# A change to a kernel

A Trainium2 kernel in raw Bass. Each change is traced through the code before it is run; then its result is given, and at the end why.

## The inputs

The reference program's inputs, by name, type and shape:

~~~text
L0_attn_x: float32 [2, 1024, 256]
L0_attn_W_qkv: float32 [8192, 256]
L0_attn_W_z: float32 [4096, 256]
L0_attn_W_b: float32 [32, 256]
L0_attn_W_a: float32 [32, 256]
L0_attn_W_out: float32 [256, 4096]
L0_attn_conv_w: float32 [8192, 4]
L0_attn_dt_bias: float32 [32]
L0_attn_A_log: float32 [32]
L0_attn_norm_w: float32 [128]
L0_ffn_gate_w: float32 [256, 64]
L0_ffn_bias: float32 [64]
L0_ffn_w_gate: float32 [64, 256, 96]
L0_ffn_w_up: float32 [64, 256, 96]
L0_ffn_w_down: float32 [64, 96, 256]
L0_ffn_ws_gate: float32 [256, 96]
L0_ffn_ws_up: float32 [256, 96]
L0_ffn_ws_down: float32 [96, 256]
~~~

## The kernel

This version passes the check below. Parts that the changes do not touch are left out, as marked.

~~~python
from contextlib import ExitStack
import concourse.bass as bass
from concourse import mybir
ALU = mybir.AluOpType
ACT = mybir.ActivationFunctionType
AX = mybir.AxisListType
F32 = mybir.dt.float32
F16 = mybir.dt.float16
U32 = mybir.dt.uint32
P = 128
B, S, H = 2, 1024, 256
KT = H // P
D = 128
NK = 16
NV = 2 * NK
C = 64
NC = S // C
# ... lines 18 to 25 left out
E = 64
TOP = 6
EG, KG = 8, 4
F = 96
CAP = 48
ROUTE_SCALE = 2.5
NTAB = 4
TOKENS = B * S
# ... lines 34 to 39 left out
def sems(ctx, nc, names):
    return {n: ctx.enter_context(nc.semaphore(n)) for n in names.split()}
def at_start(count):
    return isinstance(count, int) and count == 0
def in_register(eng, count):
    if not isinstance(count, int):
        eng.compute_val(count)
    return count
def u_half(u):
    return slice(u * C, (u + 1) * C)
class LayerNorm:
    def __init__(self, ctx, nc, name):
# ... lines 52 to 59 left out
        self.s = sems(ctx, nc, " ".join(f"{name}_{x}" for x in "averaged centred squared inverted done".split()))
# ... lines 61 to 63 left out
    def vector(self, eng, src, dst, before_group=None):
        v = self.nc.vector
        for g in range(GROUPS):
# ... lines 67 to 69 left out
            v.tensor_reduce(self.total[:, a], src[:, a], AX.X, ALU.add).then_inc(self.sem("averaged"), 1)
            eng.wait_ge(self.sem("averaged"), 2 * g + 1)
            v.tensor_scalar(self.mean[:, a], self.total[:, a], -1.0 / H, None, ALU.mult).then_inc(self.sem("averaged"), 1)
            eng.wait_ge(self.sem("averaged"), 2 * g + 2)
            v.tensor_tensor(dst[:, a], src[:, a], self.mean[:, a].unsqueeze(2).broadcast_to([P, GC, H]),
                            ALU.add).then_inc(self.sem("centred"), 1)
        for g in range(GROUPS):
            a = slice(g * GC, (g + 1) * GC)
            eng.wait_ge(self.sem("inverted"), 2 * g + 3)
            v.tensor_tensor(dst[:, a], dst[:, a], self.inv[:, a].unsqueeze(2).broadcast_to([P, GC, H]),
                            ALU.mult).then_inc(self.sem("done"), 1)
    def scalar(self, eng, dst):
        a = self.nc.scalar
        for g in range(GROUPS):
            eng.wait_ge(self.sem("centred"), g + 1)
            for c in range(g * GC, (g + 1) * GC):
                if c:
                    eng.wait_ge(self.sem("squared"), c)
                a.activation(self.squares[:], dst[:, c], ACT.Square, accum_out=self.sumsq[:, c:c + 1]).then_inc(self.sem("squared"), 1)
    def gpsimd(self, eng):
        p = self.nc.gpsimd
        p.memset(self.minus_half[:], -0.5).then_inc(self.sem("inverted"), 1)
        for g in range(GROUPS):
            a = slice(g * GC, (g + 1) * GC)
            eng.wait_ge(self.sem("squared"), (g + 1) * GC)
            p.tensor_scalar(self.var[:, a], self.sumsq[:, a], 1.0 / H, EPS_LN, ALU.mult, ALU.add).then_inc(self.sem("inverted"), 1)
            eng.wait_ge(self.sem("inverted"), 2 * g + 2)
            p.tensor_tensor(self.inv[:, a], self.var[:, a], self.minus_half[:], ALU.pow).then_inc(self.sem("inverted"), 1)
def setup(nc, io, k):
    with ExitStack() as ctx:
        def sb(name, shape, dt=F32):
            return ctx.enter_context(nc.sbuf_tensor(name, shape, dt))
        ps = [ctx.enter_context(nc.psum_tensor(f"setup_bank{i}", [P, 512], F32)) for i in range(6)]
# ... lines 103 to 114 left out
        s = sems(ctx, nc, """x_in weights_in tables_zeroed masks_cleared masks_ready turned x_copied ba_done summed row_turned
            pre_ready gate_exp gate_log gate_step gates_done hc_done sums_out rows_copied rows_exp rows_out cols_in col_exp col_step
            cols_done""")
        flat = lambda ap: ap.rearrange("p c h -> p (c h)")
        block = ctx.enter_context(nc.Block())
        @block.sync
        def _(sp):
            for b in range(B):
                sp.dma_start(k.x_tok[b * C:(b + 1) * C], io["x"][b].rearrange("(c i) h -> i c h", i=C)).then_inc(s["x_in"], 16)
            for dst, src in ((w_ba[:], io["w_ba"]), (dt_row[:], io["dt_bias"].partition_broadcast(P)),
                             (a_row[:], io["A_log"].partition_broadcast(P)), (k.half_norm_w[:], io["norm_w"])):
                sp.dma_start(dst, src).then_inc(s["weights_in"], 16)
# ... lines 127 to 132 left out
            for src, dst in ((g_hc, g_col), (beta_hc, beta_col), (last_hc, last_col)):
                for u in range(2):
                    for b in range(B):
                        sp.dma_start(dst[u_half(u), b], src[u_half(b), u].rearrange("p j c -> p (j c)")).then_inc(s["cols_in"], 16)
            sp.wait_ge(s["rows_exp"], 1)
            sp.wait_ge(s["rows_copied"], 4)
            for src, dst in ((gT, k.g_rows), (eT, k.e_rows)):
                for b in range(B):
                    sp.dma_start(dst[0:NK].rearrange("j u r b t -> (j u) r b t")[:, :, b],
                                 src[:, b].rearrange("h (r t) -> h r t", r=NB)).then_inc(s["rows_out"], 16)
                sp.dma_start(dst[NK].rearrange("u r b t -> u (r b t)"), zeros[:]).then_inc(s["rows_out"], 16)
            sp.wait_ge(s["rows_out"], 16 * 6)
            sp.wait_ge(s["tables_zeroed"], 16 * NTAB * ZPARTS)
        @block.gpsimd
        def _(pool):
# ... lines 148 to 161 left out
            g_.affine_select(out=k.ident[:], in_=k.ident[:], compare_op=ALU.not_equal, fill=1.0, base=0,
                             pattern=[[-1, P]], channel_multiplier=1)
            g_.affine_select(out=tri[:], in_=tri[:], compare_op=ALU.is_ge, fill=0.0, base=0,
                             pattern=[[1, P]], channel_multiplier=-1).then_inc(s["masks_cleared"], 1)
            steps = 2
            for u in range(2):
                h = u_half(u)
                for make in (lambda: g_.memset(halves[h, h], 1.0),
                             lambda: g_.affine_select(out=k.ident_half[h], in_=k.ident_half[h], compare_op=ALU.not_equal, fill=1.0,
                                                      base=0, pattern=[[-1, C]], channel_multiplier=1),
                             lambda: g_.affine_select(out=k.mask_l[h], in_=k.mask_l[h], compare_op=ALU.is_gt, fill=NEG, base=0,
                                                      pattern=[[-1, C]], channel_multiplier=1),
                             lambda: g_.affine_select(out=k.mask_u[h], in_=k.mask_u[h], compare_op=ALU.is_ge, fill=NEG, base=0,
                                                      pattern=[[1, C]], channel_multiplier=-1)):
# ... lines 176 to 183 left out
        def _(dve):
# ... lines 185 to 189 left out
            for i in range(2):
                a8 = slice(i * 8, (i + 1) * 8)
                v.tensor_tensor(pre[:, a8], ps[2 + i][:].rearrange("p (c h) -> p c h", c=8)[:, :, NV:],
                                dt_row[:].unsqueeze(1).broadcast_to([P, 8, NV]), ALU.add).then_inc(s["gate_step"], 1)
# ... lines 194 to 204 left out
            v.tensor_tensor(g[:], soft[:], neg_a[:].unsqueeze(1).broadcast_to([P, NC, NV]), ALU.mult).then_inc(s["gates_done"], 1)
            dve.wait_ge(s["summed"], 1)
            v.tensor_copy(flat(g_sum[:]), ps[4][:]).then_inc(s["sums_out"], 1)
            v.tensor_copy(flat(g_last[:]), ps[5][:]).then_inc(s["sums_out"], 1)
# ... lines 209 to 215 left out
            for i in range(4):
                v.tensor_copy(gT[:, :, i * 4 * C:(i + 1) * 4 * C].rearrange("h b (c i) -> h c b i", i=C),
                              ps[i][0:NV].rearrange("h (c b i) -> h c b i", c=4, b=B)).then_inc(s["rows_copied"], 1)
# ... lines 219 to 228 left out
        def _(act):
            a = nc.scalar
            ln.scalar(act, xn)
            for c in range(NC):
                act.wait_ge(s["turned"], c + 1)
                a.copy(k.xT[:, :, c], ps[c % 2][:, 0:KT * P].rearrange("p (k b i) -> p k b i", k=KT, b=B)).then_inc(s["x_copied"], 1)
# ... lines 235 to 239 left out
            a.activation(soft[:], g[:], ACT.Ln, bias=k.ones_col[:]).then_inc(s["gate_log"], 1)
            for i in range(2):
                a8 = slice(i * 8, (i + 1) * 8)
                last = a.activation(beta[:, a8], ps[2 + i][:].rearrange("p (c h) -> p c h", c=8)[:, :, 0:NV], ACT.Sigmoid)
            last.then_inc(s["gate_exp"], 1)
# ... lines 245 to 251 left out
        def _(pe):
            pe.wait_ge(s["masks_ready"], 1)
            for c in range(NC):
# ... lines 255 to 259 left out
                mm.then_inc(s["turned"], 1)
# ... lines 261 to 269 left out
            nc.tensor.matmul(ps[5][:], halves[:], flat(g[:]), start=True, stop=True).then_inc(s["summed"], 1)
# ... lines 271 to 275 left out
def delta_rule(nc, io, k, pairs):
    with ExitStack() as ctx:
        def sb(name, shape, dt=F32):
            return ctx.enter_context(nc.sbuf_tensor(name, shape, dt))
# ... lines 280 to 323 left out
        s = sems(ctx, nc, """w_in w_z_in conv_w_in w_out_in g_in e_in started
# ... lines 325 to 339 left out
        def _(sp):
            def load_projection(pair):
                src = io["w_proj"][bass.ds(pair, 1)].rearrange("o p k t c -> (o p) k t c")
                sp.dma_start(w_proj[:], src[:, :, 0:Z_]).then_inc(s["w_in"], 16)
                sp.dma_start(conv_w[:], io["conv_w"][bass.ds(pair, 1)].rearrange("o p t w -> (o p) t w")).then_inc(s["conv_w_in"], 16)
            def load_w_z(pair):
                src = io["w_proj"][bass.ds(pair, 1)].rearrange("o p k t c -> (o p) k t c")
                sp.dma_start(w_z[:], src[:, :, Z_:]).then_inc(s["w_z_in"], 16)
            def load_w_out(pair):
                sp.dma_start(w_out[:], io["w_out"][bass.ds(pair, 1)].rearrange("o p u h -> (o p) u h")).then_inc(s["w_out_in"], 16)
            def load_g(pair, rr):
                for u in range(2):
                    src = k.g_rows[bass.ds(pair, 1), u, bass.ds(rr, 1)].rearrange("o q b t -> (o q) (b t)")
                    sp.dma_start(g_blk[u_half(u)], src.broadcast_to([C, B * BLK])).then_inc(s["g_in"], 16)
            def load_e(pair, rr):
                for u in range(2):
                    src = k.e_rows[bass.ds(pair, 1), u, bass.ds(rr, 1)].rearrange("o q b t -> (o q) (b t)")
                    sp.dma_start(e_blk[:, u], src.broadcast_to([P, B * BLK])).then_inc(s["e_in"], 16)
# ... lines 358 to 367 left out
            def body(pair, rr, n):
                ahead = lambda by: (pair, rr + by) if rr_is_low(rr, by) else (pair + 1, rr + by - NB)
                if isinstance(rr, int) and rr == NB - 2:
                    sp.wait_ge(s["projected_v"], n + 2)
                    sp.wait_ge(s["conv_steps"], 12 * n + 24)
                    load_projection(pair + 1)
                if isinstance(rr, int) and rr == NB - 1:
                    sp.wait_ge(s["projected_z"], n + 1)
                    load_w_z(pair + 1)
                sp.wait_ge(s["qg_ready"], n + 2)
                load_e(*ahead(2))
                sp.wait_ge(s["diffed"], n + 3)
                load_g(*ahead(3))
                if isinstance(rr, int) and rr == NB - 1:
                    sp.wait_ge(s["y_projected"], 2 * n + 2)
                    load_w_out(pair + 1)
# ... lines 384 to 394 left out
        def _(pe):
            te = nc.tensor
# ... lines 397 to 421 left out
            def turn(m, q, p):
                pe.wait_ge(s["kqv_ready"], 2 * m + 2)
                for b in range(B):
                    te.transpose(bank[2][:, b * P:(b + 1) * P], kkq[:, q, b, p, 0:2].rearrange("p u i -> p (u i)"), k.ident[:])
                    mm = te.transpose(bank[2][:, (2 + b) * P:(3 + b) * P], vs[:, b, p].rearrange("p u i -> p (u i)"), k.ident[:])
                mm.then_inc(s["turned"], 1)
# ... lines 428 to 540 left out
            def body(pair, rr, n, odd, crossing, last):
# ... lines 542 to 590 left out
        def _(act):
# ... lines 592 to 620 left out
            def token_major(m, q, p):
                act.wait_ge(s["turned"], 2 * m + p + 1)
# ... lines 623 to 629 left out
            def take_u(m):
                act.wait_ge(s["u_turned"], m + 1)
                a.copy(UL[:, 0, :, 0], bank[4][:].rearrange("p (b x) -> p b x", b=2 * B)[:, :, 0:C]).then_inc(s["u_out"], 1)
# ... lines 633 to 642 left out
            def take_values(st):
                act.wait_ge(s["vt_done"], st + 1)
                a.copy(vt[:].rearrange("p b d -> p (b d)"), bank[7][:, 0:B * D]).then_inc(s["vt_out"], 1)
# ... lines 646 to 675 left out
            def body(pair, rr, n, odd, crossing, last):
                m, q, st = n + 1, 1 - odd, 2 * n
                token_major(m, q, 0)
                take_u(m)
                take_values(st)
                take_ul(m, 1)
                core_squares(st)
                if crossing and not last:
                    act.wait_ge(s["conv_w_in"], 16 * (pair + 2))
                take_raw(n + 2, 0)
                take_ul(m, 2)
                token_major(m, q, 1)
                core_scaled(st)
                take_ul(m, 3)
                tanh_conv(n + 2, 0)
                take_ul(m, 4)
                take_raw(n + 2, 1)
                take_values(st + 1)
                take_ul(m, 5)
                square_kq(n + 2, odd)
                core_squares(st + 1)
                core_scaled(st + 1)
                tanh_conv(n + 2, 1)
                tanh_z(n + 1)
                decays(n + 2)
            per_pair(act, body)
        @block.vector
        def _(dve):
# ... lines 704 to 711 left out
            def silu(m, i, q):
# ... lines 713 to 720 left out
                else:
                    if not at_start(m):
                        dve.wait_ge(s["turned"], 2 * m)
# ... lines 724 to 778 left out
            def add_y(st, chunk):
                dve.wait_ge(s["y_projected"], st + 1)
                y = k.y_sum[:, bass.ds(chunk, 1)].rearrange("p o h -> p (o h)")
                v.tensor_tensor(y, bank[2][:, 0:H], y, ALU.add).then_inc(s["y_added"], 1)
# ... lines 783 to 801 left out
            def body(pair, rr, n, odd, crossing, last):
                m, q, st, slot = n + 1, 1 - odd, 2 * n, 2 * odd
                make_r(st, slot)
                make_l(m, q)
                take_p(m, 2, q)
                convolve(n + 2, 0)
                convolve(n + 2, 1)
                update(st, False)
                take_p(m, 3, q)
                make_r(st + 1, slot + 1)
                silu(n + 2, 0, odd)
                take_p(m, 4, q)
                gate(st, odd, 0)
                convolve(n + 2, 2)
                take_p(m, 5, q)
                convolve(n + 2, 3)
                update(st + 1, last)
                add_y(st, 2 * rr)
                take_ssq(n + 2)
                gate(st + 1, odd, 1)
                take_p(m, 6, q)
                silu(n + 2, 1, odd)
                silu_z(n + 1, q)
                add_y(st + 1, 2 * rr + 1)
            per_pair(dve, body)
        @block.gpsimd
        def _(pool):
# ... lines 829 to 863 left out
            def scales(m, q):
# ... lines 865 to 878 left out
                scaled, loaded = in_register(pool, m + 1), in_register(pool, 32 * m + 32)
                ready()
                pool.wait_ge(s["q_steps"], scaled)
                pool.wait_ge(s["e_in"], loaded)
# ... lines 883 to 885 left out
            def decay_queries(m, q):
                pool.wait_ge(s["e_in"], 32 * m + 32)
                if not isinstance(m, int):
# ... lines 889 to 894 left out
            def first_product(m):
                pool.wait_ge(s["p_out"], 5 * m + 1)
                pool.wait_ge(s["u_out"], m + 1)
                mm = g.tensor_tensor(prod[:, 0], UL[:, 0, :, 0], k.ident_half[:].unsqueeze(1).broadcast_to([P, 2 * B, C]), ALU.add)
                mm.then_inc(s["p1_ready"], 1)
            def decay_state(st, n, slot):
# ... lines 901 to 903 left out
                g.tensor_tensor(f(state_d), f(state), s_dec[:, slot].rearrange("p b u -> p (b u)").unsqueeze(2).broadcast_to([P, 2 * B, D]),
                                ALU.mult).then_inc(s["s_decayed"], 1)
            def rms_factor(st, slot):
                pool.wait_ge(s["squares_out"], 2 * st + 2)
                g.tensor_tensor(core_ms[:], core_ss[:], q_scale2[:, slot], ALU.mult).then_inc(s["f_steps"], 1)
                first = in_register(pool, 3 * st + 1)
# ... lines 910 to 930 left out
            def body(pair, rr, n, odd, crossing, last):
                m, q, st, slot = n + 1, 1 - odd, 2 * n, 2 * odd
                decay_state(st, n, slot)
                decay_queries(m, q)
                history(n + 2, crossing and not last)
                first_product(m)
                gate_differences(n + 2)
                rms_factor(st, slot)
                decay_state(st + 1, n, slot + 1)
                rms_factor(st + 1, slot + 1)
                norms(n + 2)
                scales(n + 2, odd)
            per_pair(pool, body)
class Kept:
    def __init__(self, ctx, nc):
        def sb(name, shape):
            return ctx.enter_context(nc.sbuf_tensor(name, shape, F32))
        self.x_tok = sb("x_tok", [P, NC, H])
        self.y_sum = sb("y_sum", [P, NC, H])
        self.xT = sb("xT", [P, KT, NC, B, C])
        self.ident = sb("ident", [P, P])
        self.ident_half = sb("ident_half", [P, C])
        self.ones_col = sb("ones_col", [P, 1])
# ... lines 954 to 962 left out
        self.token_rows = nc.dram_tensor("token_rows", (TOKENS, H + E), F32, kind="Internal").ap()
        self.tables = [nc.dram_tensor(f"table{t}", (TOKENS + CAP, H), F32, kind="Internal").ap() for t in range(NTAB)]
        self.slots = ctx.enter_context(nc.sbuf_tensor("slots", [CAP, E, 2], U32))
        self.g_rows = nc.dram_tensor("g_rows", (NK + 1, 2, NB, B, BLK), F32, kind="Internal").ap()
        self.e_rows = nc.dram_tensor("e_rows", (NK + 1, 2, NB, B, BLK), F32, kind="Internal").ap()
def by_token(rows):
    return rows[0:TOKENS].rearrange("(b c i) h -> b i c h", b=B, i=C)
def route(nc, io, k):
    with ExitStack() as ctx:
        def sb(name, shape, dt=F32):
            return ctx.enter_context(nc.sbuf_tensor(name, shape, dt))
        ps = [ctx.enter_context(nc.psum_tensor(f"route_bank{i}", [P, 512], F32)) for i in range(8)]
        rows = sb("rows", [P, NC, H + E])
        hn, weights = rows[:, :, 0:H], rows[:, :, H:]
        gate_w = sb("gate_w", [P, KT, E])
        bias = sb("bias", [P, E])
        per_expert = [P, NC, E]
        scores, biased, a_, b_, c_, sel, pos = (sb(n, per_expert) for n in ("scores", "biased", "work_a", "work_b", "work_c", "sel", "pos"))
        sel16 = sb("sel16", per_expert, F16)
        per_group = [P, NC, EG]
        m1, m2, cnt, gscore, rank = (sb(n, per_group) for n in ("m1", "m2", "cnt", "gscore", "rank"))
        before = sb("before", [P, EG, EG])
        resets = sb("resets", per_expert)
        top8 = sb("top8", [P, NC, 8])
# ... lines 987 to 1003 stand in the diff
        block = ctx.enter_context(nc.Block())
        @block.sync
# ... lines 1006 to 1015 stand in the diff
            g = nc.gpsimd
            done = [0]
            def one(ins):
                ins.then_inc(s["consts"], 1)
                done[0] += 1
                pool.wait_ge(s["consts"], done[0])
            one(g.memset(tri16[:], 1.0))
            one(g.affine_select(out=tri16[:], in_=tri16[:], compare_op=ALU.is_gt, fill=0.0, base=0, pattern=[[1, P]],
                                channel_multiplier=-1))
# ... lines 1025 to 1027 left out
            one(g.memset(halves16[C:P, C:P], 1.0))
            one(g.memset(cross16[:], 0.0))
            one(g.memset(cross16[0:C, C:P], 1.0))
            one(g.memset(before[:], 1.0))
            one(g.affine_select(out=before[:], in_=before[:], compare_op=ALU.is_gt, fill=0.0, base=0, pattern=[[1, EG], [-1, EG]],
# ... lines 1033 to 1039 stand in the diff
            one(g.tensor_copy(token16[:], token_no[:]))
            one(g.iota(spare[:], pattern=[[0, 1]], base=TOKENS, channel_multiplier=1, allow_small_or_imprecise_dtypes=True))
            g.memset(earlier[:, 0:1], 0.0).then_inc(s["consts_ready"], 1)
            ln1.gpsimd(pool)
            ln2.gpsimd(pool)
        @block.scalar
        def _(act):
            a = nc.scalar
            ln1.scalar(act, hn)
            ln2.scalar(act, hn)
            for c in range(NC):
                act.wait_ge(s["turned"], c + 1)
                a.copy(k.xT[:, :, c], ps[c % 2][:, 0:KT * P].rearrange("p (k b i) -> p k b i", k=KT, b=B)).then_inc(s["copied"], 1)
            act.wait_ge(s["logits"], 1)
# ... lines 1054 to 1059 stand in the diff
            for c in range(NC):
                if c >= 2:
                    pe.wait_ge(s["copied"], c - 1)
                pe.wait_ge(ln2.sem("done"), c // GC + 1)
                for kt in range(KT):
# ... lines 1065 to 1076 stand in the diff
                r16 = rows_of(sel16[:])[:, i * 512:(i + 1) * 512]
                te.matmul(ps[4 + i][:], tri16[:], r16, start=True, stop=True)
                te.matmul(ps[6 + i][:], halves16[:], r16, start=True, stop=True)
            for c in range(NC):
                mm = te.matmul(ps[0][:, 0:E], cross16[:], sel16[:, c], start=(c == 0), stop=(c == NC - 1))
            mm.then_inc(s["counted"], 1)
# ... lines 1083 to 1096 stand in the diff
            done = [0]
            def one(ins):
# ... lines 1099 to 1111 stand in the diff
            gflat = lambda ap: ap.rearrange("p c g -> p (c g)")
            over = lambda ap: gflat(ap).unsqueeze(2).broadcast_to(wide)
            one(v.tensor_reduce(gflat(m1[:]), by_group(biased[:]), AX.X, ALU.max))
            one(v.tensor_tensor(by_group(a_[:]), by_group(biased[:]), over(m1[:]), ALU.is_equal))
            one(v.tensor_reduce(gflat(cnt[:]), by_group(a_[:]), AX.X, ALU.add))
            one(v.scalar_tensor_tensor(out=rows_of(b_[:]), in0=rows_of(a_[:]), scalar=NEG, in1=rows_of(biased[:]), op0=ALU.mult, op1=ALU.add))
            one(v.tensor_reduce(gflat(m2[:]), by_group(b_[:]), AX.X, ALU.max))
            one(v.tensor_scalar(cnt[:], cnt[:], 2.0, -2.0 * NEG, ALU.is_ge, ALU.mult))
            one(v.tensor_scalar(cnt[:], cnt[:], NEG, None, ALU.add))
# ... lines 1121 to 1126 stand in the diff
            one(v.tensor_tensor(as_pairs(a_[:]), other, own, ALU.is_gt))
            one(v.tensor_tensor(as_pairs(b_[:]), other, own, ALU.is_equal))
            one(v.tensor_tensor(b_[:], b_[:], before[:].rearrange("p g h -> p (g h)").unsqueeze(1).broadcast_to(per_expert), ALU.mult))
# ... lines 1130 to 1139 stand in the diff
            one(v.tensor_reduce(above[:], a_[:], AX.X, ALU.add))
            one(v.tensor_tensor_scan(rows_of(c_[:]), rows_of(resets[:]), rows_of(b_[:]), 0.0, ALU.mult, ALU.add))
            one(v.tensor_tensor(c_[:], c_[:], above[:].unsqueeze(2).broadcast_to(per_expert), ALU.add))
            one(v.scalar_tensor_tensor(out=rows_of(b_[:]), in0=rows_of(c_[:]), scalar=float(TOP), in1=rows_of(b_[:]), op0=ALU.is_le, op1=ALU.mult))
# ... lines 1144 to 1149 stand in the diff
            v.tensor_scalar(weights, c_[:], ROUTE_SCALE, None, ALU.mult).then_inc(s["rows_ready"], 1)
            dve.wait_ge(s["counted"], 1)
            one(v.tensor_copy(earlier[:, 0], ps[0][:, 0:E]))
            for c in range(NC):
                one(v.tensor_tensor(earlier[:, c + 1], ps[6 + c // 8][:, (c % 8) * E:(c % 8 + 1) * E], earlier[:, c], ALU.add))
            for i in range(2):
                a8 = slice(i * 8, (i + 1) * 8)
                mm = v.tensor_tensor(pos[:, a8], ps[4 + i][:].rearrange("p (c e) -> p c e", e=E), earlier[:, a8], ALU.add)
                one(mm)
            one(v.tensor_scalar(b_[:], sel[:], -2.0 * CAP, 2.0 * CAP, ALU.mult, ALU.add))
            v.tensor_tensor(place16[:], pos[:], b_[:], ALU.add).then_inc(s["ranks_ready"], 1)
            dve.wait_ge(s["ranks_ready"], 1)
# ... lines 1162 to 1174 stand in the diff
            one(v.scalar_tensor_tensor(out=k.slots[:, :, 1], in0=found[:], scalar=-1.0, in1=empty[:], op0=ALU.add, op1=ALU.add))
def experts(nc, io, k):
    with ExitStack() as ctx:
# ... lines 1178 to 1205 stand in the diff
                    sp.dma_start(w_in[:, h, t], io["w_gate_up"][bass.ds(q * NTAB + t, 1)].rearrange("o p g k f -> (o p) g k f")).then_inc(s[f"w_in_{h}"], 16)
# ... lines 1207 to 1291 stand in the diff
                        i = (g * NTAB + t) * CAP
                        for kt in range(KT):
# ... lines 1294 to 1317 stand in the diff
                act.wait_ge(s["upped"], q + 1)
                a.activation(act_g[:], ps[2 + h][0:F, 0:NTAB * CAP], ACT.Silu).then_inc(s["silued"], 1)
            per_four(act, body)
# ... lines 1321 to 1340 stand in the diff
            return ctx.enter_context(nc.sbuf_tensor(name, shape, dt))
        part = [sb(f"part{t}", [P, NC, H]) for t in range(NTAB)]
        ln = LayerNorm(ctx, nc, "ln_out")
        s = sems(ctx, nc, "paired sums out_ready stored " + " ".join(f"parts_in_{g}" for g in range(GROUPS)))
# ... lines 1345 to 1347 left out
        def _(sp):
            for g, a in enumerate(groups):
                for t in range(NTAB):
                    for b in range(B):
                        sp.dma_start(part[t][u_half(b), a], by_token(k.tables[t])[b][:, a]).then_inc(s[f"parts_in_{g}"], 16)
            for g, a in enumerate(groups):
# ... lines 1354 to 1358 left out
        def _(pool):
            for g, a in enumerate(groups):
                pool.wait_ge(s[f"parts_in_{g}"], 16 * B * NTAB)
# ... lines 1362 to 1367 left out
        def _(dve):
            v = nc.vector
            def add_parts(g):
                a = groups[g]
                dve.wait_ge(s[f"parts_in_{g}"], 16 * B * NTAB)
                v.tensor_tensor(part[1][:, a], part[1][:, a], part[0][:, a], ALU.add).then_inc(s["sums"], 1)
                dve.wait_ge(s["paired"], g + 1)
                v.tensor_tensor(k.y_sum[:, a], k.y_sum[:, a], part[2][:, a], ALU.add).then_inc(s["sums"], 1)
                dve.wait_ge(s["sums"], 3 * g + 2)
                v.tensor_tensor(k.y_sum[:, a], k.y_sum[:, a], part[1][:, a], ALU.add).then_inc(s["sums"], 1)
                dve.wait_ge(s["sums"], 3 * g + 3)
            ln.vector(dve, k.y_sum, part[0], add_parts)
            for g, a in enumerate(groups):
                dve.wait_ge(ln.sem("done"), g + 1)
                v.tensor_tensor(part[0][:, a], part[0][:, a], k.x_tok[:, a], ALU.add).then_inc(s["out_ready"], 1)
def build(nc, io, out):
    with ExitStack() as ctx:
        k = Kept(ctx, nc)
        setup(nc, io, k)
        delta_rule(nc, io, k, NK)
        route(nc, io, k)
        experts(nc, io, k)
        combine(nc, io, k, out)
def laid_out(v):
# ... lines 1392 to 1399 left out
    for pair in [*range(NK), NK - 1]:
        rows, first = tiles_of(pair)
        w_proj.append(np.stack([w[a:a + D] for w, a in zip(rows, first)]).reshape(NT, D, KT, P).transpose(3, 2, 0, 1))
        conv_w.append(np.stack([v["L0_attn_conv_w"][a:a + D] for a in first[:4]], axis=1))
        w_out.append(v["L0_attn_W_out"][:, 2 * pair * D:(2 * pair + 2) * D].reshape(H, 2, D).transpose(2, 1, 0))
    kfirst = lambda w: w.reshape(KT, P, w.shape[-1]).transpose(1, 0, 2)
    gate_up = np.stack([v["L0_ffn_w_gate"], v["L0_ffn_w_up"]], axis=1)
    return {
        "x": v["L0_attn_x"], "w_proj": np.stack(w_proj), "conv_w": np.stack(conv_w), "w_out": np.stack(w_out),
        "w_ba": np.concatenate([v["L0_attn_W_b"], v["L0_attn_W_a"]]).reshape(2 * NV, KT, P).transpose(2, 1, 0),
        "dt_bias": v["L0_attn_dt_bias"], "A_log": v["L0_attn_A_log"], "norm_w": v["L0_attn_norm_w"].reshape(D, 1),
        "gate_w": kfirst(v["L0_ffn_gate_w"]), "bias": v["L0_ffn_bias"],
        "w_gate_up": gate_up.reshape(E, 2, KT, P, F).transpose(0, 3, 1, 2, 4), "w_down": v["L0_ffn_w_down"],
        "ws_gate": kfirst(v["L0_ffn_ws_gate"]), "ws_up": kfirst(v["L0_ffn_ws_up"]), "ws_down": v["L0_ffn_ws_down"],
    }
def kernel(**inputs):
# ... lines 1416 to 1419 left out
    arrays, io = {}, {}
    for name, a in laid_out({n: np.asarray(a) for n, a in inputs.items()}).items():
        arrays[f"in_{name}"] = np.ascontiguousarray(a)
        io[name] = nc.dram_tensor(f"in_{name}", a.shape, mybir.dt.from_np(a.dtype), kind="ExternalInput").ap()
    out = nc.dram_tensor("out", (B, S, H), F32, kind="ExternalOutput").ap()
    build(nc, io, out)
    got = run_bass_kernel_spmd(nc, [arrays], core_ids=[0])
    return got.results[0]["out"]
~~~

## The check

Each version is built for the chip and then run in the instruction-level simulator with its race detector on. The run must end, and the outputs must be finite and agree with the reference within bounds. A version can fail by a data race, a semaphore race, a deadlock, NaN or inf, wrong values, a read of memory that it has not written, or a refusal by the build. The simulator fills memory that was never written with NaN and refuses most reads of bytes that still belong to an earlier tile.

## Change 1, to the kernel above

~~~diff
--- before.py
+++ after.py
@@ -987,17 +987,21 @@
         above, wsum, winv = sb("above", [P, NC]), sb("wsum", [P, NC]), sb("winv", [P, NC])
         earlier = sb("earlier", [P, NC + 1, E])
         tri16, halves16, cross16 = (sb(n, [P, P], F16) for n in ("tri16", "halves16", "cross16"))
-        slot_no = sb("slot_no", [P, CAP], F16)
+        slot_no = sb("slot_no", [P, CAP, E], F16)
         place16 = sb("place16", per_expert, F16)
-        onehot = sb("onehot", [P, 2, E, CAP], F16)
+        onehot = sb("onehot", [P, 2, CAP, E], F16)
         token_no = sb("token_no", [P, NC])
         token16 = sb("token16", [P, NC], F16)
-        found_row = sb("found_row", [1, E * CAP])
+        found_row = sb("found_row", [1, CAP * E])
         found = sb("found", [CAP, E])
         empty, spare = sb("empty", [CAP, E]), sb("spare", [CAP, 1])
+        wsg, wsu, wsd = sb("wsg", [P, KT, F]), sb("wsu", [P, KT, F]), sb("wsd", [F, H])
+        sh_g = sb("sh_g", [F, 512])
+        sh_h = sb("sh_h", [F, 2, 512])
+        NSH = 4
         ln1, ln2 = LayerNorm(ctx, nc, "ln_attn"), LayerNorm(ctx, nc, "ln_mid")
         s = sems(ctx, nc, """loaded added consts consts_ready turned copied logits scored step top_done sel_ready counted
-            ranks_ready onehot_ready matched row_out spread rows_ready rows_out """)
+            ranks_ready onehot_ready matched row_out spread rows_ready rows_out sh_up sh_silu sh_hidden sh_down sh_out """)
         rows_of = lambda ap: ap.rearrange("p c e -> p (c e)")
         by_group = lambda ap: ap.rearrange("p c (g e) -> p (c g) e", g=EG)
         wide = [P, NC * EG, E // EG]
@@ -1006,10 +1010,14 @@
         def _(sp):
             sp.dma_start(gate_w[:], io["gate_w"]).then_inc(s["loaded"], 16)
             sp.dma_start(bias[:], io["bias"].partition_broadcast(P)).then_inc(s["loaded"], 16)
+            for dst, src in ((wsg, "ws_gate"), (wsu, "ws_up"), (wsd, "ws_down")):
+                sp.dma_start(dst[:], io[src]).then_inc(s["loaded"], 16)
             sp.wait_ge(s["rows_ready"], 1)
             sp.wait_ge(ln2.sem("done"), GROUPS)
             for b in range(B):
                 sp.dma_start(by_token(k.token_rows)[b], rows[u_half(b)]).then_inc(s["rows_out"], 16)
+            sp.wait_ge(s["row_out"], 6)
+            sp.dma_start(found[:], found_row[:].rearrange("o (s e) -> o s e", e=E)).then_inc(s["spread"], 16)
             sp.wait_ge(s["rows_out"], 32)
         @block.gpsimd
         def _(pool):
@@ -1033,7 +1041,7 @@
                                 channel_multiplier=0))
             one(g.memset(resets[:], 1.0))
             one(g.memset(resets[:, :, 0:1], 0.0))
-            one(g.iota(slot_no[:], pattern=[[1, CAP]], base=0, channel_multiplier=0, allow_small_or_imprecise_dtypes=True))
+            one(g.iota(slot_no[:], pattern=[[1, CAP], [0, E]], base=0, channel_multiplier=0, allow_small_or_imprecise_dtypes=True))
             for b in range(B):
                 one(g.iota(token_no[u_half(b)], pattern=[[C, NC]], base=1 + b * S, channel_multiplier=1,
                            allow_small_or_imprecise_dtypes=True))
@@ -1054,6 +1062,15 @@
             for i in range(2):
                 mm = a.activation(scores[:, i * 8:(i + 1) * 8], ps[2 + i][:].rearrange("p (c e) -> p c e", e=E), ACT.Sigmoid)
             mm.then_inc(s["scored"], 1)
+            for q in range(NSH):
+                act.wait_ge(s["sh_up"], q + 1)
+                if q >= 1:
+                    act.wait_ge(s["sh_hidden"], q)
+                a.activation(sh_g[:], ps[4 + 2 * (q % 2)][0:F, :], ACT.Silu).then_inc(s["sh_silu"], 1)
+                for c in range(4):
+                    n = 4 * q + c
+                    act.wait_ge(s["sh_down"], n + 1)
+                    a.copy(k.y_sum[:, n], ps[n % 2][:, 0:H]).then_inc(s["sh_out"], 1)
         @block.tensor
         def _(pe):
             te = nc.tensor
@@ -1065,12 +1082,27 @@
                     mm = te.transpose(ps[c % 2][:, kt * P:(kt + 1) * P], hn[:, c, kt * P:(kt + 1) * P], k.ident[:])
                 mm.then_inc(s["turned"], 1)
             pe.wait_ge(s["copied"], NC)
-            pe.wait_ge(s["loaded"], 32)
+            pe.wait_ge(s["loaded"], 16 * 5)
             for c in range(NC):
                 for kt in range(KT):
                     mm = te.matmul(ps[2 + c // 8][:, (c % 8) * E:(c % 8 + 1) * E], k.xT[:, kt, c].rearrange("p b i -> p (b i)"),
                                    gate_w[:, kt], start=(kt == 0), stop=(kt == KT - 1))
             mm.then_inc(s["logits"], 1)
+            for q in range(NSH):
+                if q >= 2:
+                    pe.wait_ge(s["sh_hidden"], q - 1)
+                for g, w in enumerate((wsg, wsu)):
+                    for kt in range(KT):
+                        mm = te.matmul(ps[4 + 2 * (q % 2) + g][0:F, :], w[:, kt], k.xT[:, kt, 4 * q:4 * q + 4].rearrange("p c b i -> p (c b i)"),
+                                       start=(kt == 0), stop=(kt == KT - 1))
+                mm.then_inc(s["sh_up"], 1)
+                pe.wait_ge(s["sh_hidden"], q + 1)
+                for c in range(4):
+                    n = 4 * q + c
+                    if n >= 2:
+                        pe.wait_ge(s["sh_out"], n - 1)
+                    te.matmul(ps[n % 2][:, 0:H], sh_h[:, q % 2, c * P:(c + 1) * P], wsd[:], start=True, stop=True).then_inc(s["sh_down"], 1)
+            pe.wait_ge(s["sh_out"], NC)
             pe.wait_ge(s["sel_ready"], 1)
             pe.wait_ge(s["consts_ready"], 1)
             for i in range(2):
@@ -1083,14 +1115,10 @@
             pe.wait_ge(s["ranks_ready"], 1)
             for c in range(NC):
                 pe.wait_ge(s["onehot_ready"], c + 1)
-                flat = onehot[:, c % 2].rearrange("p e s -> p (e s)")
+                flat = onehot[:, c % 2].rearrange("p s e -> p (s e)")
                 for q in range(6):
                     mm = te.matmul(ps[q][0:1, :], token16[:, c:c + 1], flat[:, q * 512:(q + 1) * 512], start=(c == 0), stop=(c == NC - 1))
                 mm.then_inc(s["matched"], 1)
-            pe.wait_ge(s["row_out"], 6)
-            for e in range(E):
-                mm = te.matmul(ps[6][0:CAP, e:e + 1], found_row[:, e * CAP:(e + 1) * CAP], k.ones_col[0:1], start=True, stop=True)
-            mm.then_inc(s["spread"], 1)
         @block.vector
         def _(dve):
             v = nc.vector
@@ -1099,13 +1127,18 @@
                 ins.then_inc(s["step"], 1)
                 done[0] += 1
                 dve.wait_ge(s["step"], done[0])
+            def shared_hidden(q):
+                dve.wait_ge(s["sh_silu"], q + 1)
+                if q >= 2:
+                    dve.wait_ge(s["sh_down"], 4 * (q - 1))
+                v.tensor_tensor(sh_h[:, q % 2], ps[4 + 2 * (q % 2) + 1][0:F, :], sh_g[:], ALU.mult).then_inc(s["sh_hidden"], 1)
             ln1.vector(dve, k.y_sum, hn)
             for g in range(GROUPS):
                 a = slice(g * GC, (g + 1) * GC)
                 dve.wait_ge(ln1.sem("done"), g + 1)
                 v.tensor_tensor(k.x_tok[:, a], k.x_tok[:, a], hn[:, a], ALU.add).then_inc(s["added"], 1)
             ln2.vector(dve, k.x_tok, hn, lambda g: dve.wait_ge(s["added"], g + 1))
-            dve.wait_ge(s["loaded"], 32)
+            dve.wait_ge(s["loaded"], 16 * 5)
             dve.wait_ge(s["scored"], 1)
             dve.wait_ge(s["consts_ready"], 1)
             one(v.tensor_tensor(biased[:], scores[:], bias[:].unsqueeze(1).broadcast_to(per_expert), ALU.add))
@@ -1121,6 +1154,7 @@
             one(v.tensor_tensor(cnt[:], cnt[:], m1[:], ALU.min))
             one(v.tensor_tensor(m2[:], m2[:], cnt[:], ALU.max))
             one(v.tensor_tensor(gscore[:], m1[:], m2[:], ALU.add))
+            shared_hidden(0)
             pairs = [P, NC, EG, EG]
             as_pairs = lambda ap: ap.rearrange("p c (g h) -> p c g h", g=EG)
             other, own = gscore[:].unsqueeze(2).broadcast_to(pairs), gscore[:].unsqueeze(3).broadcast_to(pairs)
@@ -1130,10 +1164,12 @@
             one(v.tensor_tensor(a_[:], a_[:], b_[:], ALU.add))
             one(v.tensor_reduce(gflat(rank[:]), a_[:].rearrange("p c (g h) -> p (c g) h", g=EG), AX.X, ALU.add))
             one(v.tensor_scalar(rank[:], rank[:], float(KG), NEG, ALU.is_ge, ALU.mult))
+            shared_hidden(1)
             one(v.tensor_tensor(by_group(c_[:]), by_group(biased[:]), over(rank[:]), ALU.add))
             for c in range(NC):
                 v.max(out=top8[:, c], in_=c_[:, c]).then_inc(s["top_done"], 1)
             dve.wait_ge(s["top_done"], NC)
+            shared_hidden(2)
             least = top8[:, :, TOP - 1:TOP].broadcast_to(per_expert)
             one(v.tensor_tensor(a_[:], c_[:], least, ALU.is_gt))
             one(v.tensor_tensor(b_[:], c_[:], least, ALU.is_equal))
@@ -1144,6 +1180,7 @@
             one(v.tensor_tensor(sel[:], a_[:], b_[:], ALU.add))
             v.tensor_copy(sel16[:], sel[:]).then_inc(s["sel_ready"], 1)
             one(v.tensor_tensor(c_[:], scores[:], sel[:], ALU.mult))
+            shared_hidden(3)
             one(v.tensor_reduce(wsum[:], c_[:], AX.X, ALU.add))
             one(v.reciprocal(winv[:], wsum[:]))
             one(v.tensor_tensor(c_[:], c_[:], winv[:].unsqueeze(2).broadcast_to(per_expert), ALU.mult))
@@ -1162,13 +1199,11 @@
             for c in range(NC):
                 if c >= 2:
                     dve.wait_ge(s["matched"], c - 1)
-                v.tensor_tensor(onehot[:, c % 2], place16[:, c].unsqueeze(2).broadcast_to([P, E, CAP]),
-                                slot_no[:].unsqueeze(1).broadcast_to([P, E, CAP]), ALU.is_equal).then_inc(s["onehot_ready"], 1)
+                v.tensor_tensor(onehot[:, c % 2], place16[:, c].unsqueeze(1).broadcast_to([P, CAP, E]), slot_no[:], ALU.is_equal).then_inc(s["onehot_ready"], 1)
             dve.wait_ge(s["matched"], NC)
             for q in range(6):
                 v.tensor_copy(found_row[:, q * 512:(q + 1) * 512], ps[q][0:1, :]).then_inc(s["row_out"], 1)
-            dve.wait_ge(s["spread"], 1)
-            one(v.tensor_copy(found[:], ps[6][0:CAP, 0:E]))
+            dve.wait_ge(s["spread"], 16)
             one(v.tensor_scalar(k.slots[:, :, 0], found[:], -1.0, 0.0, ALU.add, ALU.max))
             one(v.tensor_scalar(spare[:], spare[:], 1.0, None, ALU.add))
             one(v.tensor_scalar(empty[:], found[:], 0.0, spare[:], ALU.is_equal, ALU.mult))
@@ -1178,28 +1213,22 @@
         def sb(name, shape, dt=F32):
             return ctx.enter_context(nc.sbuf_tensor(name, shape, dt))
         ps = [ctx.enter_context(nc.psum_tensor(f"moe_bank{i}", [P, 512], F32)) for i in range(8)]
-        wsg, wsu, wsd = sb("wsg", [P, KT, F]), sb("wsu", [P, KT, F]), sb("wsd", [F, H])
         w_in = sb("w_gate_up", [P, 2, NTAB, 2, KT, F])
         w_down = sb("w_down", [F, 2, NTAB, H])
-        at = sb("slot_rows", [CAP, 2, NTAB, 2], U32)
-        xg = sb("gathered", [CAP, 2, NTAB, H + E])
+        at = sb("slot_rows", [CAP, 4, NTAB, 2], U32)
+        xg = sb("gathered", [CAP, 4, NTAB, H + E])
         xgT = sb("gatheredT", [P, 2, NTAB, KT, CAP])
         act_g = sb("act_g", [F, NTAB * CAP])
         hidden = sb("hidden", [F, 2, NTAB * CAP])
-        scaled = sb("scaled", [CAP, 2, NTAB, H])
+        scaled = sb("scaled", [CAP, 4, NTAB, H])
         credit = sb("credit", [1, 1])
-        sh_g = sb("sh_g", [F, 2, 512])
-        sh_h = sb("sh_h", [F, 2, 512])
-        s = sems(ctx, nc, "sh_in pool_started sh_up sh_silu sh_hidden sh_down sh_out located " +
-                 "turned turn_out upped silued multiplied downed weighted w_in_0 w_in_1 gathered_0 gathered_1 " +
+        s = sems(ctx, nc, "pool_started located " +
+                 "turned turn_out upped silued multiplied downed weighted w_in_0 w_in_1 gathered_0 gathered_1 gathered_2 gathered_3 " +
                  " ".join(f"added_{t}" for t in range(NTAB)))
-        NSH = 4
-        ROUNDS = E // (2 * NTAB)
+        FOURS = E // NTAB
         block = ctx.enter_context(nc.Block())
         @block.sync
         def _(sp):
-            for dst, src in ((wsg, "ws_gate"), (wsu, "ws_up"), (wsd, "ws_down")):
-                sp.dma_start(dst[:], io[src]).then_inc(s["sh_in"], 16)
             def load(q, h):
                 four = bass.ds(q * NTAB, NTAB)
                 for t in range(NTAB):
@@ -1207,85 +1236,73 @@
                 sp.dma_start(w_down[:, h], io["w_down"][four].rearrange("e f h -> f e h")).then_inc(s[f"w_in_{h}"], 16)
             for h in range(2):
                 load(h, h)
-            with sp.Fori(0, ROUNDS - 1) as r:
+            with sp.Fori(0, FOURS // 2 - 1) as r:
                 for h in range(2):
                     sp.wait_ge(s["downed"], 2 * r + h + 1)
                     load(2 * r + 2 + h, h)
             for h in range(2):
-                sp.wait_ge(s[f"w_in_{h}"], 16 * (NTAB + 1) * ROUNDS)
+                sp.wait_ge(s[f"w_in_{h}"], 16 * (NTAB + 1) * (FOURS // 2))
         @block.gpsimd
         def _(pool):
             g = nc.gpsimd
-            def gather(q, r, h):
-                e0 = q * NTAB
-                if not isinstance(q, int):
-                    scaled_ = in_register(pool, q - 1)
-                    landed = in_register(pool, 16 * (q - 1))
+            def gather(q, w):
+                if not (isinstance(q, int) and q < 4):
+                    used = in_register(pool, q - 3)
                     pool.wait_ge(s["pool_started"], 1)
-                    pool.wait_ge(s["weighted"], scaled_)
-                    for t in range(NTAB):
-                        pool.wait_ge(s[f"added_{t}"], landed)
-                g.tensor_copy(at[:, h], k.slots[:, bass.ds(e0, NTAB)]).then_inc(s["located"], 1)
+                    pool.wait_ge(s["weighted"], used)
+                g.tensor_copy(at[:, w], k.slots[:, bass.ds(q * NTAB, NTAB)]).then_inc(s["located"], 1)
                 made = in_register(pool, q + 1)
                 pool.wait_ge(s["pool_started"], 1)
                 pool.wait_ge(s["located"], made)
                 for t in range(NTAB):
-                    g.indirect_dma_start(xg[:, h, t], None, k.token_rows, bass.IndirectOffsetOnAxis(ap=at[:, h, t, 0:1], axis=0),
-                                         bounds_check=TOKENS - 1, oob_is_err=True).then_inc(s[f"gathered_{h}"], 16)
-            def add(q, h):
+                    g.indirect_dma_start(xg[:, w, t], None, k.token_rows, bass.IndirectOffsetOnAxis(ap=at[:, w, t, 0:1], axis=0),
+                                         bounds_check=TOKENS - 1, oob_is_err=True).then_inc(s[f"gathered_{w}"], 16)
+            def add(q, w):
                 done = in_register(pool, q + 1)
-                pool.wait_ge(s["pool_started"], 1)
+                if not (isinstance(q, int) and q == 0):
+                    landed = in_register(pool, 16 * q)
+                    pool.wait_ge(s["pool_started"], 1)
+                    for t in range(NTAB):
+                        pool.wait_ge(s[f"added_{t}"], landed)
+                else:
+                    pool.wait_ge(s["pool_started"], 1)
                 pool.wait_ge(s["weighted"], done)
-                if isinstance(q, int) and q == 2 * ROUNDS - 1:
-                    for t in range(NTAB):
-                        pool.wait_ge(s[f"added_{t}"], 16 * q)
                 for t in range(NTAB):
-                    g.indirect_dma_start(k.tables[t], bass.IndirectOffsetOnAxis(ap=at[:, h, t, 1:2], axis=0), scaled[:, h, t], None,
+                    g.indirect_dma_start(k.tables[t], bass.IndirectOffsetOnAxis(ap=at[:, w, t, 1:2], axis=0), scaled[:, w, t], None,
                                          bounds_check=TOKENS + CAP - 1, oob_is_err=True, compute_op=ALU.add).then_inc(s[f"added_{t}"], 16)
             g.memset(credit[:], 0.0).then_inc(s["pool_started"], 1)
-            for h in range(2):
-                gather(h, 0, h)
-            with pool.Fori(0, ROUNDS - 1) as r:
-                for h in range(2):
-                    add(2 * r + h, h)
-                    gather(2 * r + 2 + h, r + 1, h)
-            for h in range(2):
-                add(2 * ROUNDS - 2 + h, h)
+            for q in range(3):
+                gather(q, q)
+            gather(3, 3)
+            add(0, 0)
+            with pool.Fori(1, FOURS // 4) as r:
+                for w in range(4):
+                    add(4 * r + w - 3, (w + 1) % 4)
+                    gather(4 * r + w, w)
+            for q in range(FOURS - 3, FOURS):
+                add(q, q % 4)
             for t in range(NTAB):
-                pool.wait_ge(s[f"added_{t}"], 16 * 2 * ROUNDS)
+                pool.wait_ge(s[f"added_{t}"], 16 * FOURS)
         def per_four(eng, body):
-            with eng.Fori(0, ROUNDS) as r:
+            with eng.Fori(0, FOURS // 2) as r:
                 for h in range(2):
                     body(2 * r + h, r, h)
         @block.tensor
         def _(pe):
             te = nc.tensor
-            pe.wait_ge(s["sh_in"], 48)
-            for q in range(NSH):
-                if q >= 2:
-                    pe.wait_ge(s["sh_hidden"], q - 1)
-                for g, w in enumerate((wsg, wsu)):
-                    for kt in range(KT):
-                        mm = te.matmul(ps[2 * (q % 2) + g][0:F, :], w[:, kt], k.xT[:, kt, 4 * q:4 * q + 4].rearrange("p c b i -> p (c b i)"),
-                                       start=(kt == 0), stop=(kt == KT - 1))
-                mm.then_inc(s["sh_up"], 1)
-                pe.wait_ge(s["sh_hidden"], q + 1)
-                for c in range(4):
-                    n = 4 * q + c
-                    if n >= 2:
-                        pe.wait_ge(s["sh_out"], n - 1)
-                    te.matmul(ps[4 + n % 2][:, 0:H], sh_h[:, q % 2, c * P:(c + 1) * P], wsd[:], start=True, stop=True).then_inc(s["sh_down"], 1)
-            pe.wait_ge(s["sh_out"], NC)
-            def body(q, r, h):
+            def turn(r, w):
+                h = w % 2
                 landed = in_register(pe, 16 * NTAB * (r + 1))
-                pe.wait_ge(s["sh_in"], 48)
-                pe.wait_ge(s[f"gathered_{h}"], landed)
+                pe.wait_ge(s["pool_started"], 1)
+                pe.wait_ge(s[f"gathered_{w}"], landed)
                 for t in range(NTAB):
                     for kt in range(KT):
                         i = (t * KT + kt) * CAP
-                        mm = te.transpose(ps[h][:, i:i + CAP], xg[:, h, t, kt * P:(kt + 1) * P], k.ident[0:CAP, 0:CAP])
+                        mm = te.transpose(ps[h][:, i:i + CAP], xg[:, w, t, kt * P:(kt + 1) * P], k.ident[0:CAP, 0:CAP])
                 mm.then_inc(s["turned"], 1)
-                pe.wait_ge(s[f"w_in_{h}"], 16 * (NTAB + 1) * (r + 1))
+            def body(q, r, w, last=False):
+                h, r2 = w % 2, 2 * r + w // 2
+                pe.wait_ge(s[f"w_in_{h}"], 16 * (NTAB + 1) * (r2 + 1))
                 pe.wait_ge(s["turn_out"], q + 1)
                 for g in range(2):
                     for t in range(NTAB):
@@ -1294,24 +1311,22 @@
                             mm = te.matmul(ps[2 + h][0:F, i:i + CAP], w_in[:, h, t, g, kt], xgT[:, h, t, kt],
                                            start=(kt == 0), stop=(kt == KT - 1))
                 mm.then_inc(s["upped"], 1)
+                if not last:
+                    turn(r + w // 3, (w + 1) % 4)
                 pe.wait_ge(s["multiplied"], q + 1)
                 for t in range(NTAB):
                     mm = te.matmul(ps[4 + 2 * h + t // 2][0:CAP, (t % 2) * H:(t % 2 + 1) * H], hidden[:, h, t * CAP:(t + 1) * CAP],
                                    w_down[:, h, t], start=True, stop=True)
                 mm.then_inc(s["downed"], 1)
-            per_four(pe, body)
+            turn(0, 0)
+            with pe.Fori(0, FOURS // 4 - 1) as r:
+                for w in range(4):
+                    body(4 * r + w, r, w)
+            for w in range(4):
+                body(FOURS - 4 + w, FOURS // 4 - 1, w, w == 3)
         @block.scalar
         def _(act):
             a = nc.scalar
-            for q in range(NSH):
-                act.wait_ge(s["sh_up"], q + 1)
-                if q >= 2:
-                    act.wait_ge(s["sh_hidden"], q - 1)
-                a.activation(sh_g[:, q % 2], ps[2 * (q % 2)][0:F, :], ACT.Silu).then_inc(s["sh_silu"], 1)
-                for c in range(4):
-                    n = 4 * q + c
-                    act.wait_ge(s["sh_down"], n + 1)
-                    a.copy(k.y_sum[:, n], ps[4 + n % 2][:, 0:H]).then_inc(s["sh_out"], 1)
             def body(q, r, h):
                 act.wait_ge(s["turned"], q + 1)
                 a.copy(xgT[:, h].rearrange("p t k s -> p (t k s)"), ps[h][:, 0:NTAB * KT * CAP]).then_inc(s["turn_out"], 1)
@@ -1321,20 +1336,18 @@
         @block.vector
         def _(dve):
             v = nc.vector
-            for q in range(NSH):
-                dve.wait_ge(s["sh_silu"], q + 1)
-                if q >= 2:
-                    dve.wait_ge(s["sh_down"], 4 * (q - 1))
-                v.tensor_tensor(sh_h[:, q % 2], ps[2 * (q % 2) + 1][0:F, :], sh_g[:, q % 2], ALU.mult).then_inc(s["sh_hidden"], 1)
-            def body(q, r, h):
+            def body(q, w):
+                h = w % 2
                 dve.wait_ge(s["silued"], q + 1)
                 v.tensor_tensor(hidden[:, h], ps[2 + h][0:F, NTAB * CAP:2 * NTAB * CAP], act_g[:], ALU.mult).then_inc(s["multiplied"], 1)
                 dve.wait_ge(s["downed"], q + 1)
                 for t in range(NTAB):
-                    mm = v.tensor_scalar(scaled[:, h, t], ps[4 + 2 * h + t // 2][0:CAP, (t % 2) * H:(t % 2 + 1) * H],
-                                         xg[:, h, t, bass.ds(H + q * NTAB + t, 1)], None, ALU.mult)
+                    mm = v.tensor_scalar(scaled[:, w, t], ps[4 + 2 * h + t // 2][0:CAP, (t % 2) * H:(t % 2 + 1) * H],
+                                         xg[:, w, t, bass.ds(H + q * NTAB + t, 1)], None, ALU.mult)
                 mm.then_inc(s["weighted"], 1)
-            per_four(dve, body)
+            with dve.Fori(0, FOURS // 4) as r:
+                for w in range(4):
+                    body(4 * r + w, w)
 def combine(nc, io, k, out):
     with ExitStack() as ctx:
         def sb(name, shape, dt=F32):
~~~

### Trace

1. The hunks, in order.
- Route buffers: `slot_no` becomes [P, CAP, E]; `onehot` becomes [P, 2, CAP, E]; `wsg`, `wsu`, `wsd`, `sh_g` (now single) and `sh_h` move in; five `sh_*` semaphores are new.
- Route sync: three weight loads on `loaded`; a DMA `found_row` -> `found` on `spread`.
- Route gpsimd: iota pattern [[1, CAP], [0, E]].
- Route scalar: shared Silu from banks 4/6, copies from banks 0/1 to `y_sum`.
- Route tensor: shared matmuls to banks 4-7 and 0/1; the bank 6 spread matmuls go.
- Route vector: `shared_hidden(0..3)`, new one-hot order, wait on `spread` 16.
- Experts: `at`, `xg`, `scaled` get four slots; gathers run three ahead of adds; PE turns q+1 before the down product of q; the shared code leaves.

2. Space in route. Growth per partition: `slot_no` +6048, weights 768+768+1024, `sh_g` 2048, `sh_h` 4096, about 14.4 KiB. Route's printed buffers come to about 104 KiB besides the norms, Kept's printed ones to about 50 KiB. That is far below roughly 208 KiB. In experts, `xg` is 4·4·320·4 = 20480 bytes and `scaled` 16384, also small.

3. Loads. `loaded` receives 5·16 = 80, and both PE and DVE wait for `16 * 5`, the full total, so no partial count can satisfy either. The first read of `wsg` follows PE's wait. ACT and DVE never read the weights.

4. Shared expert, q=0. PE has waited `copied` 16, so banks 0 and 1 are free. It fills banks 4 and 5, sets `sh_up` 1, and waits `sh_hidden` 1. ACT first emits `scored`, then Silu to `sh_g`. DVE gets past `scored`, reaches `shared_hidden(0)`, reads bank 5 and `sh_g`, and sets `sh_hidden` 1. PE writes n=0,1; for n=2 it waits `sh_out` 1, which is ACT's copy of n=0 from bank 0.
q=1: banks 6, 7 are first written. Can ACT overwrite the single `sh_g` early? `act.wait_ge(s["sh_hidden"], q)` is 1, after DVE's read.
q=2: PE waits `sh_hidden` 1 before banks 4/5; that multiply had followed `sh_silu` 1, so both readers are done. DVE waits `sh_down` 4 before `sh_h[:, 0]`.
q=3: waits are `sh_hidden` 2, and `sh_down` 8 for `sh_h[:, 1]`. Both suffice.

5. Could DVE and PE block each other? DVE between its four calls needs only its own `step` and `top_done`. PE waits `sel_ready` only after `sh_out` 16, and `sel_ready` is raised before `shared_hidden(3)`; DVE waits `counted` only after that call. ACT needs `sh_down` alone, up to n+1. The order is acyclic.

6. Bank reuse. Rank matmuls write banks 4-7 and 0 after `pe.wait_ge(s["sh_out"], NC)`; the sixteenth copy follows the last `sh_down`, which follows `sh_hidden` 4. Each multiply has one PSUM input, and the F=96 by 512 fp32 output is exactly one bank. `y_sum` is overwritten by ACT; its earlier reader is `ln1.vector`, finished before ln2 and the transposes that lead to `sh_down`. Layout: `sh_h` column c*P+(b i) lands on partition (b i) of chunk n, matching `y_sum`.

7. One-hot. `place16[:, c].unsqueeze(1)` repeats over slots, `slot_no[s, e]` = s, so onehot[s, e] marks slot s of expert e. The flattened row is s·64+e, in six pieces of 512 = 3072. Double buffering still waits `matched` c-1. Banks 0-5 are overwritten after `ranks_ready`, past DVE's reads of 0, 4, 5.

8. The new DMA. SP waits `row_out` 6, all six DVE copies. The source is [1, 48, 64] from one partition; its later dims step within that partition, which is how DMA treats them in the Trainium skill's "DMA: Bandwidth & Descriptors" page. The destination is [48, 64], same 3072 elements in the same order. Does the builder demand equal rank? No printed line settles it; the element counts match. DVE waits the full 16 before reading `found`. SP cannot be stuck earlier: it needs `rows_ready` and ln2 `done`, both raised before DVE's wait.

9. Pool schedule. Gathers 0..3 fill slots 0..3, then add(0, 0) waits `weighted` 1. r=1, w=0: add(1, 1) waits `added_t` 16 and `weighted` 2; gather(4, 0) waits `weighted` 1. Is `at[:, 0]` still read by add 0's DMA? add(1) has already waited for it to land. `xg[:, 0]` was last read by DVE for q=0, covered by `weighted` 1. Middle r=2, w=3: add(8, 0), `added` 128, then gather(11, 3) with `weighted` 8, which covers q=7 in slot 3. Last loop trip r=3, w=3: add(12, 0), gather(15, 3); then adds 13, 14, 15 in slots 1, 2, 3. The final wait 256 = 16·16 matches.

10. Does DVE overwrite `scaled[:, 0]` at q=4 while add 0 reads it? PE's turn of q=4 waits `gathered_0` 128, whose gather was issued after `added` 16, and DVE's q=4 follows through the PE and ACT chain. `gathered_w` has one batch in flight per slot, and each `added_t` one DMA in flight, so neither count can be met by a mixture.

11. PE reorder. turn(0,0), then body(0): up, turn(0,1), down. turn(q+1) writes bank (q+1)%2, last read by ACT for q-1; `turn_out` q+1 was already awaited. ACT then writes `xgT[(q+1)%2]`; the matmuls of q-1 precede turn(q+1) on PE, whose matmuls complete in order.
The removed implication is that `turned` q+2 once implied `multiplied` q+1. Who now guards `act_g`? ACT waits `upped` q+2, raised after PE's wait for `multiplied` q+1 in body(q). Closed there.
Banks 4+2h: down(q) follows `multiplied` q+1, which DVE issues after its reads for q-2, and VectorE is strict FIFO.

12. Progress: turn(q') sits before down(q'-1). gather(q') needs add(q'-3), hence `weighted` q'-2, i.e. DVE body q'-3, whose down product is already issued. Counts: r2 = 2r + w//2 gives w_in trip q//2; for w=3 turn(r+1, 0) asks for 64(r+2), right. The last body skips the turn. SP's seven trips reload after `downed` q+1, final 16·5·8.

13. No fault was found. The riskiest access is ACT's rewrite of `act_g` after the early turn, closed by `act.wait_ge(s["upped"], q + 1)`; next come slot reuse in `at` and `scaled`, closed by the `landed` waits. The residual doubt is the builder's view of the rank-3 source DMA. The forecast is a pass.

Verdict before the run: it passes the check (chance of passing: 83 in 100).

### Result

The version passed the check.

## Why change 1 passed

A near version failed with a data race:

~~~text
RaceCondition: Single-core race (core 0)
WRITE(slot_rows) without proper synchronization with prior op READ(slot_rows) that updates added_0 to 16, but this WRITE only waited on added_0 >= 0.
Prior Instruction I-5106 :  PL DMACopy out=[dt.float32@table0_set:[[256, 2096], [1, 256]]] in=[dt.float32@scaled_set:[[4096, 48], [1, 256]], dt.uint32@slot_rows_set+1:[[32, 48], [1, 1]], R[Pool_val_2095_5104]] queue=qPoolDynamic mode=Copy oob_is_err=True cce_op=AluOpType.add single_packet=False ant_dge_precooked=False  update:S[added_0]+=16
[cut]
~~~

From that version to this one:

~~~diff
--- before.py
+++ after.py
@@ -1278,6 +1278,6 @@
             with pool.Fori(1, FOURS // 4) as r:
                 for w in range(4):
+                    add(4 * r + w - 3, (w + 1) % 4)
                     gather(4 * r + w, w)
-                    add(4 * r + w - 3, (w + 1) % 4)
             for q in range(FOURS - 3, FOURS):
                 add(q, q % 4)
~~~

The easiest place to break is the reuse of a slot of `at`, whose indices the accumulating DMA still reads after `add` has issued it. In the loop, `add(4 * r + w - 3, (w + 1) % 4)` stands before `gather(4 * r + w, w)`. At r=1, w=0, `add(1, 1)` waits `added_t` >= 16 for every table. Pool can then issue the `tensor_copy` of `gather(4, 0)` into `at[:, 0]` only after all four DMAs of add 0 have finished. In general, `add(q-3)` waits 16(q-3), so add q-4, the last user of the slot of gather q, is done.

The near version has the two calls swapped. `gather(4, 0)` then has only `pool_started` and `weighted` >= 1, and `add(0, 0)` skips the `added_t` wait. The message says exactly this: I-5106 reads `slot_rows` at offset +1, the destination index of table 0, and raises `added_0` to 16, while the write "only waited on added_0 >= 0". The write is likely the copy of `gather(4, 0)`; its instruction is not printed. `weighted` shows that VectorE has filled `scaled`, not that the DMA has read it or its indices. The rule is the message's: a write needs proper synchronization with the earlier read, given here by the wait on `added_t`, the semaphore that this read updates. The Trainium skill adds that only the full 16 shows that a DMA is complete.

On a chip. No chip run of this version is shown, and a pass in the simulator leaves that open.

The trace in hindsight. The forecast was right. Step 9 decided it: it asked whether `at[:, 0]` was still being read and closed that with the wait of `add(1, 1)`. Its numbers recount: 16 at q=1, `added` 128 and `weighted` 8 at r=2, w=3, and 256 at the end. Step 10 carried the same wait over to `scaled`.

Step 5 is false in "ACT needs `sh_down` alone": in the shared loop it also waits `sh_up` at q + 1 and, from q=1, `sh_hidden` at q. The order stays acyclic, since PE raises `sh_up` and VectorE raises `sh_hidden` ahead of those needs.

The doubt in step 8 about the three-dimensional source of the new DMA is settled for the build and the simulator by the pass.

To carry over. When a software pipeline is deepened and a gather's index buffer is reused, check that the wait for the earlier DMA that reads that slot comes before the new write on the issuing engine; a semaphore showing that the DMA's data was produced does not cover its reads.
